# A change to a kernel

A Trainium2 kernel in raw Bass. Each change is traced through the code before it is run; then its result is given, and at the end why.

## The inputs

From the reference program:

~~~python
kernel_name = 'mk_gnn_resnorm_d1_gnn_r8_366a8a'
~~~

The reference program's inputs, by name, type and shape:

~~~text
x: float32 [6250, 256]
src: int32 [200000]
dst: int32 [200000]
edge_attr_16: float32 [200000, 16]
edge_attr_4: float32 [200000, 4]
L0_gnn_W_up0: float32 [64, 64]
L0_gnn_W_up1: float32 [64, 64]
L0_gnn_M1: float32 [16, 64]
L0_gnn_M2: float32 [64, 64]
L0_gnn_M3: float32 [64, 64]
L0_gnn_M4: float32 [64, 256]
L0_gnn_W_lin0: float32 [64, 64]
L0_gnn_W_lin1: float32 [64, 64]
L0_gnn_Wsc0: float32 [64, 64]
L0_gnn_Wsc1: float32 [64, 64]
L0_gnn_Wc0: float32 [64, 5]
L0_gnn_Wc1: float32 [64, 4]
L0_gnn_WB0: float32 [64, 64]
L0_gnn_WB1: float32 [64, 64]
L0_gnn_gamma0: float32 [64]
L0_gnn_beta0: float32 [64]
L0_gnn_gamma1: float32 [64]
~~~

## The kernel

This version passes the check below. Parts that the changes do not touch are left out, as marked.

~~~python
from contextlib import ExitStack
import concourse.bass as bass
from concourse import mybir
from concourse.alu_op_type import AluOpType as ALU
ACT = mybir.ActivationFunctionType
AX = mybir.AxisListType
F32 = mybir.dt.float32
I32 = mybir.dt.int32
BF16 = mybir.dt.bfloat16
P = 128
C = 64
J = 4
F = J * C
TG = 8
GE = TG * P
SLOTS = 4
BANKS = 4
CH = 2
STRIP = P // BANKS
NEAR = 24
REACH = 88
# ... lines 22 to 30 left out
    def __init__(self, nodes, edges):
        self.nodes = nodes
        self.edges = edges
        self.tiles = -(-(nodes + REACH) // (2 * P))
        self.half = self.tiles * P
        self.chunks = -(-self.tiles // CH)
        self.rows = 2 * self.half
        self.groups = SLOTS * (-(-edges // (GE * SLOTS)))
        self.edge_tiles = self.groups * TG
        self.padded_edges = self.groups * GE
        self.full_tiles = -(-edges // P)
        self.dump = self.rows
        self.sum_rows = self.rows + P
        self.rounds = self.groups // SLOTS
        self.early = self.tiles - LATE
        self.hand_tiles = self.rounds // TURN
        self.node_from = self.rounds - self.early
# ... lines 48 to 52 left out
    def __init__(self, misfit, misfit_made, patterns, copied, up_out, sz):
        self.misfit, self.misfit_made = misfit, misfit_made
        self.patterns, self.copied, self.up_out = patterns, copied, up_out
        self.tiles, self.chunks = sz.tiles, sz.chunks
        self.counts = {}
# ... lines 58 to 71 left out
def at_least(engine, semaphore, value):
    if isinstance(value, int) and value <= 0:
        return
    engine.wait_ge(semaphore, value)
# ... lines 76 to 108 left out
    last = count // 2 - 2
# ... lines 110 to 117 left out
def slot_of(i, u, ahead=0):
    return i + (u + ahead) // SLOTS, (u + ahead) % SLOTS
def build(nc, x_cm, edges_in, hand_in, dst_pt, dst_rows, first_dst, rbf_in, w_up_dram, table_dram, out, sz):
    G = sz.groups
    with ExitStack() as top:
        def sem(name):
            return top.enter_context(nc.semaphore(name))
        def keep(name, shape, dt=F32):
            return top.enter_context(nc.sbuf_tensor(name, shape, dt))
# ... lines 127 to 129 left out
        fold_halves = keep("fold_halves", [P, P])
        x = keep("x", [P, sz.tiles, J, P])
        sums = keep("sums", [P, 2, sz.rows])
        table = keep("table", [P, WEIGHT_COLUMNS])
        at = 0
        parts = {}
# ... lines 136 to 139 left out
        eps_col = keep("eps_col", [P, 1])
# ... lines 141 to 144 left out
        base_i = keep("base_i", [P, G], I32)
# ... lines 146 to 157 left out
        with ExitStack() as ctx:
            def sb(name, shape, dt=F32):
                return ctx.enter_context(nc.sbuf_tensor(name, shape, dt))
# ... lines 161 to 175 left out
            up_ps = [[ctx.enter_context(nc.psum_tensor(f"up_ps{s}_{q}", [P, J, 2, C], F32))
# ... lines 177 to 233 left out
            def _(dve):
# ... lines 235 to 295 left out
                for h in range(2):
                    dots = w_m4[:, h * F + 2 * C:h * F + 3 * C]
                    nc.vector.tensor_scalar(dots, dots, float(3.0 ** -0.5), None, ALU.mult).then_inc(dve_step, 1)
                dve.wait_ge(dve_step, 12 + 2 * (BANKS - 1))
# ... lines 300 to 302 left out
            def _(pe):
                pe.wait_ge(w_up_in, 16)
                def project(k):
# ... lines 306 to 309 left out
                    for q, t in enumerate(chunks[k]):
                        for j in range(J):
                            last = nc.tensor.matmul(up_ps[s][q][:, j, :, :], x[:, t, j, :],
                                                    w_up[:, min(j, 1), :], start=True, stop=True)
                        last.then_inc(up_done, 1)
                for k in range(len(chunks)):
                    project(k)
# ... lines 317 to 332 stand in the diff
    def tiles_of(g, b):
        return min(2, max(0, full(g) - first_tile(b)))
    w_m1, w_m2, w_m3, w_m4 = parts["w_m1"], parts["w_m2"], parts["w_m3"], parts["w_m4"]
    with ExitStack() as ctx:
        def sb(name, shape, dt=F32):
            return ctx.enter_context(nc.sbuf_tensor("near_" + name, shape, dt))
        def ps(name, shape):
            return ctx.enter_context(nc.psum_tensor("near_" + name, shape, F32))
        def sem(name):
            return ctx.enter_context(nc.semaphore("near_" + name))
        X = [sb(f"X{s}", [P, TG + (s == SLOTS - 1), F]) for s in range(SLOTS)]
        hand_idx = sb("hand_idx", [1, P], I32)
        hid = sb("hid", [P, 4 * P])
        node.b.append(hid[:, :].rearrange("p (j n) -> p j n", j=J))
        hid3 = [sb(f"hid3_{s}", [P, 4 * P]) for s in range(2)]
        prod = [sb(f"prod{s}", [P, TG, 8, C]) for s in range(2)]
        hot = [sb(f"hot{s}", [P, TG, 4, NEAR]) for s in range(2)]
        strips = [sb(f"strips{s}", [P, F]) for s in range(2)]
        shift = [sb(f"shift{s}", [P, REACH]) for s in range(2)]
# ... lines 352 to 360 stand in the diff
        mark_ps = ps("mark_ps", [P, 512])
        lanes = mark_ps[:, 0:REACH]
        marks = mark_ps[:, P:P + TG * NEAR].rearrange("p (t w) -> p t w", t=TG)
        acc = mark_ps[:, 3 * P:4 * P]
        gathered = [sem(f"gathered{s}") for s in range(SLOTS)]
        mm1, mm2, mm3, mm4 = sem("mm1"), sem("mm2"), sem("mm3"), sem("mm4")
# ... lines 367 to 370 left out
        summed, strips_out = sem("summed"), sem("strips_out")
# ... lines 372 to 426 left out
        def _(pe):
# ... lines 428 to 435 left out
            def in_cells(weights, done):
                clear(pe, cells_cleared)
                for q in range(2):
                    for h in range(2):
                        rows = slice(h * C, (h + 1) * C)
                        nc.tensor.matmul(hid_ps[q * C:(q + 1) * C, h, :], weights[rows, rows],
                                         hid[rows, q * 2 * P:(q + 1) * 2 * P], start=True, stop=True).then_inc(done, 1)
# ... lines 443 to 448 left out
            def layer4(g, u, r):
                if r == 0:
                    pe.wait_ge(act3, g + 1)
                for k in range(2):
# ... lines 453 to 464 stand in the diff
                    pe.wait_ge(hot_done, g + 1)
                    pe.wait_ge(prod_done, BANKS * g + sum(tiles_of(g, b) > 0 for b in range(BANKS)))
                    at_least(pe, strips_out, g)
                    at_least(pe, added, g)
                for c in range(4):
                    for b in range(BANKS):
                        if k >= tiles_of(g, b) and (k > 0 or c > 0):
                            continue
                        t = first_tile(b) + k
                        rows = slice(strip_of(b), strip_of(b) + NEAR)
                        if c == 0:
                            done = nc.tensor.matmul(strip_ps[rows, :, :], hot[u % 2][:, t, 0, :],
# ... lines 477 to 481 left out
                if k == 1:
                    done.then_inc(summed, 1)
            def to_nodes(g, u):
# ... lines 485 to 489 left out
                done.then_inc(shifted, 1)
            def step(i, u, k, m, r):
                g = SLOTS * i + u
                static = isinstance(g, int)
                ni, nu = slot_of(i, u, 1)
                ahead = not (static and g + 1 >= G)
                here = not (static and g >= G)
                if ahead:
                    if k is not None and u == 0:
                        at_least(pe, node.o_squared, k)
                    if k is not None and u == 1:
                        pe.wait_ge(node.sq_done, k + 1)
                    layer1(ni, nu)
                if not (static and g < 2):
# ... lines 504 to 530 stand in the diff
                layer2(0, 0)
                layer3(0, 0)
# ... lines 533 to 540 stand in the diff
                g = SLOTS * i + u
                out = (hid, hid, hid3[u % 2])[layer]
                act.wait_ge((mm1, mm2, mm3)[layer], (2, 4, 4)[layer] * (g + 1))
                if layer == 2:
                    at_least(act, mm4, BANKS * (g - 1))
                nc.scalar.activation(out[:, :].rearrange("p (r n) -> p r n", r=2), hid_ps, ACT.Silu).then_inc((act1, act2, act3)[layer], 1)
            def copy_strips(g, u):
                act.wait_ge(summed, g + 1)
                at_least(act, shifted, g - 1)
                nc.scalar.activation(strips[u % 2][:, :], sum_ps[:, 0:F], ACT.Copy).then_inc(strips_out, 1)
            def step(i, u, k, m, r):
                g = SLOTS * i + u
                static = isinstance(g, int)
                ni, nu = slot_of(i, u, 1)
                if not (static and g + 1 >= G):
                    silu(0, ni, nu)
                    silu(1, ni, nu)
# ... lines 558 to 564 stand in the diff
                if static and g == G - 1:
                    node.take(act, sz.early, 1, late_ps[sz.early], 0)
            with path.fast(act):
                path.begin(act)
                silu(0, 0, 0)
                silu(1, 0, 0)
# ... lines 571 to 578 stand in the diff
                dve.wait_ge(loaded[u], 16 * n_in * (i + 1))
                at_least(dve, hot_done, g)
                at_least(dve, summed, g - 1)
                nc.vector.tensor_tensor(marks, lanes[:, 0:NEAR].unsqueeze(1).to_broadcast([P, TG, NEAR]),
                                        rel[:, bass.ds(g * TG, TG)].unsqueeze(2).to_broadcast([P, TG, NEAR]),
                                        ALU.is_equal).then_inc(marked, 1)
                dve.wait_ge(marked, g + 1)
                nc.vector.tensor_tensor(hot[u % 2][:, :, :, :],
                                        marks.unsqueeze(2).to_broadcast([P, TG, 4, NEAR]),
                                        sh[u][:, :, :].unsqueeze(3).to_broadcast([P, TG, 4, NEAR]),
                                        ALU.mult).then_inc(hot_done, 1)
# ... lines 590 to 594 left out
            def products(g, i, u, m, r, b):
# ... lines 596 to 598 left out
                t = from_t = slice(first_tile(b), first_tile(b) + n)
                if b == 0:
                    turn = TG * TURN - (u == SLOTS - 1)
                    dve.wait_ge(gathered[u], 16 * (turn * m + TG * r + full(g) - in_hand(u, m, r)))
                    at_least(dve, summed, g - 1)
                if b == BANKS - 1 and in_hand(u, m, r):
# ... lines 605 to 611 stand in the diff
                for v in range(2):
                    done = nc.vector.tensor_tensor(prod[u % 2][:, t, 1 + 3 * v:4 + 3 * v, :],
                                                   tpw_ps[b][:, 0:n, 1 + v:2 + v, :].to_broadcast([P, n, 3, C]),
                                                   x1, ALU.mult)
                done.then_inc(prod_done, 1)
            def add_nodes(g):
                first = dve.value_load(base_i[0:1, bass.ds(g, 1)], min_val=0, max_val=sz.rows - REACH)
                here = sums[:, :, bass.ds(first, REACH)]
                dve.wait_ge(shifted, g + 1)
                at_least(dve, added, g)
                nc.vector.tensor_tensor(here, node_ps, here, ALU.add).then_inc(added, 1)
            def step(i, u, k, m, r):
                g = SLOTS * i + u
# ... lines 625 to 634 stand in the diff
                if here:
                    for b in range(BANKS):
# ... lines 637 to 659 stand in the diff
    reduce_lag = 2
    copy_lag = 2
    scatter_lag = 3
    w_m1, w_m2, w_m3, w_m4 = parts["w_m1"], parts["w_m2"], parts["w_m3"], parts["w_m4"]
    with ExitStack() as ctx:
        def sb(name, shape, dt=F32):
            return ctx.enter_context(nc.sbuf_tensor("any_" + name, shape, dt))
        def ps(name, shape):
            return ctx.enter_context(nc.psum_tensor("any_" + name, shape, F32))
        def sem(name):
            return ctx.enter_context(nc.semaphore("any_" + name))
        room = sums[:, :, :].rearrange("p b n -> p (b n)")
        each = TG * (C + F)
        X = [room[:, s * each:(s + 1) * each].rearrange("p (t f) -> p t f", t=TG) for s in range(SLOTS)]
        part = room[:, SLOTS * each:(SLOTS + 1) * each].rearrange("p (t k c) -> p t k c", t=TG, k=5)
        hid1 = sb("hid1", [P, 4 * P])
        hid2 = sb("hid2", [P, 4 * P])
        hid3 = [sb(f"hid3_{s}", [P, 4 * P]) for s in range(2)]
        scaled = [sb(f"scaled{s}", [P, TG, 2, C]) for s in range(2)]
# ... lines 679 to 686 left out
        before = sb("before", [P, TG, P], BF16)
# ... lines 688 to 696 left out
        hid_ps = [ps(f"hid_ps{b}", [P, 4 * P]) for b in range(2)]
        tpw_ps = [ps(f"tpw_ps{b}", [P, 2, J, C]) for b in range(4)]
# ... lines 699 to 705 left out
        mm4 = sem("mm4")
# ... lines 707 to 715 left out
        summed = sem("summed")
# ... lines 717 to 797 left out
            def layer4(g, u, q):
                if q == 0:
                    pe.wait_ge(act3, g + 1)
                at_least(pe, part_done, 4 * g - 4 + q + 1)
                nc.tensor.matmul(tpw_ps[q][:, :, :, :], hid3[u % 2][:, q * P:(q + 1) * P],
                                 w_m4[:, :], start=True, stop=True).then_inc(mm4, 1)
# ... lines 804 to 1019 left out
def collect(nc, block, path, sz, sums_dram, identity, sums, node):
    tiles = sz.rows // P
    with ExitStack() as ctx:
        def sem(name):
            return ctx.enter_context(nc.semaphore("collect_" + name))
        def ps(name, shape):
            return ctx.enter_context(nc.psum_tensor("collect_" + name, shape, F32))
        rows = [ctx.enter_context(nc.sbuf_tensor(f"collect_rows{s}", [P, F], F32)) for s in range(2)]
        turn_ps = [ps(f"turn_ps{s}", [P, 2, P]) for s in range(2)]
        tile_ps = ps("tile_ps", [P, 2, 2 * P])
        acc = ps("acc", [P, P])
# ... lines 1031 to 1033 left out
        def _(sp):
            def load(i, s):
                n = 2 * i + s
                at_least(sp, turned, n - 1)
                sp.dma_start(rows[s][:, :], sums_dram[bass.ds(n * P, P), :]).then_inc(rows_in[s], 16)
            with path.general(sp):
                in_pairs(sp, load, tiles)
                sp.wait_ge(node.o_squared, sz.tiles)
        @block.tensor
        def _(pe):
            def turn(i, s):
# ... lines 1045 to 1047 left out
                for b in range(2):
                    done = nc.tensor.transpose(turn_ps[s][:, b, :], rows[s][:, b * P:(b + 1) * P], identity[:, :])
                done.then_inc(turned, 1)
            with path.general(pe):
                in_pairs(pe, turn, tiles)
                pe.wait_ge(kept, tiles)
                for k in range(sz.tiles):
# ... lines 1055 to 1060 stand in the diff
                n = 2 * i + s
                act.wait_ge(turned, n + 1)
                nc.scalar.activation(sums[:, :, bass.ds(n * P, P)], turn_ps[s][:, :, :], ACT.Copy).then_inc(kept, 1)
            with path.general(act):
                in_pairs(act, keep, tiles)
                for k in range(sz.tiles):
                    node.take(act, k, 0, tile_ps, k)
                    node.give(act, k, 0, tile_ps)
# ... lines 1069 to 1081 stand in the diff
            return ctx.enter_context(nc.semaphore("node_" + name))
        self.nc, self.sums = nc, sums
        self.x = x
        self.w_lin = parts["w_lin"].rearrange("p (v c) -> p v c", v=3)
        self.w_self, self.w_back = (parts[name].rearrange("p (v c) -> p v c", v=2) for name in ("w_self", "w_back"))
        self.poly0, self.poly1 = parts["poly0"], parts["poly1"]
        self.a = [sb(f"a{s}", [P, J, P]) for s in range(2)]
# ... lines 1089 to 1100 stand in the diff
        nc = self.nc
        for j in range(J):
            for h in range(2):
                done = nc.tensor.matmul(bank[:, j // 2, j % 2 * P:(j % 2 + 1) * P], self.w_lin[:, (0, 1, 2, 1)[j], C - h * C:C - h * C + P],
                                        self.sums[:, j // 2, bass.ds(k * (2 * P) + h * P, P)],
                                        start=h == 0, stop=h == 1)
        done.then_inc(self.a_done, 1)
# ... lines 1108 to 1117 stand in the diff
    def contract(self, dve, k, s, acc, part):
        nc, step = self.nc, self.poly_step
        a0, a1, vv = self.a[s][:, 0, :], self.a[s][:, 1:4, :], self.vv[s][:, :]
        if part == 0:
            at_least(dve, self.b_done, 2 * k)
            dve.wait_ge(self.a_out, k + 1)
            nc.vector.tensor_scalar(acc, a0, self.poly1[:, 2:3], self.poly1[:, 1:2], ALU.mult,
                                    ALU.add).then_inc(step, 1)
        if part == 1:
            dve.wait_ge(step, 7 * k + 1)
            nc.vector.tensor_tensor(acc, acc, a0, ALU.mult).then_inc(step, 1)
            dve.wait_ge(self.sq_done, k + 1)
            nc.vector.tensor_reduce(vv, self.a_sq[s][:, :, :].rearrange("p j n -> p n j"), AX.X,
                                    ALU.add).then_inc(step, 1)
        if part == 2:
            dve.wait_ge(step, 7 * k + 3)
            nc.vector.scalar_tensor_tensor(out=acc, in0=vv, scalar=self.poly1[:, 3:4], in1=acc, op0=ALU.mult,
                                           op1=ALU.add).then_inc(step, 1)
        if part == 3:
            dve.wait_ge(step, 7 * k + 4)
            nc.vector.scalar_tensor_tensor(out=self.b[s][:, 1:4, :], in0=acc.unsqueeze(1).to_broadcast([P, 3, P]),
                                           scalar=self.poly1[:, 0:1], in1=a1, op0=ALU.add,
                                           op1=ALU.mult).then_inc(self.b_done, 1)
        if part == 4:
            dve.wait_ge(self.b_done, 2 * k + 1)
            nc.vector.tensor_scalar(acc, a0, self.poly0[:, 3:4], self.poly0[:, 1:2], ALU.mult,
                                    ALU.add).then_inc(step, 1)
        if part == 5:
            dve.wait_ge(step, 7 * k + 5)
            nc.vector.tensor_tensor(acc, acc, a0, ALU.mult).then_inc(step, 1)
        if part == 6:
            dve.wait_ge(step, 7 * k + 6)
            nc.vector.scalar_tensor_tensor(out=acc, in0=vv, scalar=self.poly0[:, 4:5], in1=acc, op0=ALU.mult,
                                           op1=ALU.add).then_inc(step, 1)
        if part == 7:
            dve.wait_ge(step, 7 * k + 7)
            nc.vector.scalar_tensor_tensor(out=acc, in0=acc, scalar=self.poly0[:, 0:1], in1=a0, op0=ALU.add,
                                           op1=ALU.mult).then_inc(self.acc_done, 1)
        if part == 8:
            dve.wait_ge(self.acc_done, k + 1)
            nc.vector.scalar_tensor_tensor(out=self.b[s][:, 0, :], in0=vv, scalar=self.poly0[:, 2:3], in1=acc,
                                           op0=ALU.mult, op1=ALU.add).then_inc(self.b_done, 1)
    def back(self, pe, k, s, bank):
        nc, here, b = self.nc, self.x[:, bass.ds(k, 1), :, :], self.b[s]
        pe.wait_ge(self.b_done, 2 * k + 2)
        for at, comps, v in ((bank[:, 0, 0:P], slice(0, 1), 0), (bank[:, 0, P:2 * P], slice(1, 2), 1),
                             (bank[:, 1, :], slice(2, 4), 1)):
# ... lines 1165 to 1186 stand in the diff
        def sb(name, shape, dt=F32):
            return ctx.enter_context(nc.sbuf_tensor("fin_" + name, shape, dt))
        def ps(name, shape):
# ... lines 1190 to 1204 stand in the diff
        sd = [sb(f"sd{s}", [P, Q, 2]) for s in range(2)]
        rs = [sb(f"rs{s}", [P, Q, 2]) for s in range(2)]
# ... lines 1207 to 1216 stand in the diff
        moments_cleared = sem("moments_cleared")
        y_done = sem("y_done")
        scaled = sem("scaled")
        y_out = [sem(f"y_out{s}") for s in range(2)]
        @block.sync
        def _(sp):
            for m, tiles in enumerate(batches):
# ... lines 1224 to 1226 left out
                             y[s][:, 0:len(tiles), :, :].rearrange("p q h f -> p (q h) f")).then_inc(y_out[s], 16)
            for s in range(2):
# ... lines 1229 to 1242 stand in the diff
                pe.wait_ge(z_done, 2 * (m + 1))
                for q, t in enumerate(tiles):
# ... lines 1245 to 1247 left out
                    for j in range(1, J):
                        last = nc.tensor.transpose(z_ps[s][q][:, j, :], z[s][:, q, j, :],
                                                   identity[:, :])
# ... lines 1251 to 1276 stand in the diff
                s, used = m % 2, len(tiles)
                act.wait_ge(mv_done, 2 * tiles.stop)
                nc.scalar.activation(sd[s][:, 0:used, :], mv[s][:, 0:used, :, 1], ACT.Sqrt,
                                     bias=eps_col[:, 0:1]).then_inc(sd_done, 1)
# ... lines 1281 to 1284 left out
                for q in range(used):
                    for h in range(2):
                        last = nc.scalar.activation(y[s][:, q, h, :].rearrange("p (j c) -> p j c", j=J),
                                                    z_ps[s][q][:, :, h * C:(h + 1) * C], ACT.Identity,
                                                    bias=nb[s][:, q, h:h + 1], scale=rs[s][:, q, h:h + 1])
                    last.then_inc(y_done, 1)
# ... lines 1291 to 1319 stand in the diff
                of = slice(tiles.start, tiles.stop)
                used = len(tiles)
                nc.vector.scalar_tensor_tensor(out=z[s][:, 0:used, 1, :], in0=o[:, 0, of, 1, :], scalar=gain[:, 3:4],
                                               in1=x[:, of, 1, :], op0=ALU.mult, op1=ALU.add).then_inc(z_done, 1)
                nc.vector.scalar_tensor_tensor(
# ... lines 1325 to 1327 left out
                    op1=ALU.add).then_inc(z_done, 1)
            def moments(m):
# ... lines 1330 to 1341 left out
            def scales(m):
# ... lines 1343 to 1348 left out
                nc.vector.scalar_tensor_tensor(out=nb[s][:, 0:used, :], in0=mv[s][:, 0:used, :, 0], scalar=-1.0,
                                               in1=rs[s][:, 0:used, :], op0=ALU.mult, op1=ALU.mult).then_inc(nb_done, 1)
# ... lines 1351 to 1358 left out
def lay_out_weights(w):
# ... lines 1360 to 1365 left out
    def scalar_vector(name):
        return np.concatenate([two_blocks(w[name + "0"]), two_blocks(w[name + "1"])], axis=1)
    def on_parity(name, parity):
        rows = np.zeros((2 * C, 3 * C), w[name].dtype)
        rows[parity * C:(parity + 1) * C, C:2 * C] = w[name]
# ... lines 1371 to 1377 stand in the diff
        "w_m2": two_blocks(w["M2"]), "w_m3": two_blocks(w["M3"]), "w_m4": two_blocks(m4),
        "poly0": np.tile(w["Wc0"], (2, 1)), "poly1": np.tile(w["Wc1"], (2, 1)), "affine": np.tile(affine, (2, 1)),
    }
    return scalar_vector("W_up"), np.concatenate([parts[name] for name, _width in WEIGHT_PARTS], axis=1)
def kernel(x, src, dst, edge_attr_16, edge_attr_4, **layer):
    import numpy as np
# ... lines 1384 to 1386 left out
    sz = Shapes(x.shape[0], src.shape[0])
# ... lines 1388 to 1418 left out
~~~

## The check

Each version is built for the chip and then run in the instruction-level simulator with its race detector on. The run must end, and the outputs must be finite and agree with the reference within bounds. A version can fail by a data race, a semaphore race, a deadlock, NaN or inf, wrong values, a read of memory that it has not written, or a refusal by the build. The simulator fills memory that was never written with NaN and refuses most reads of bytes that still belong to an earlier tile. The race detector takes semaphore waits and drains, with what follows from them, as order. Queue order serves between TensorE's matmuls and transposes, except in the row-tile case below; on another engine it does not order a compute instruction's write after an earlier compute instruction's read, whatever the distance. It also counts as data races, when nothing orders them, two engines on one PSUM bank and 32-partition quadrant, reads included; two matmuls from different row tiles of one tiling mode into one bank and quadrant; and two Pool instructions in which different Q7 cores both read or both write the same 16 partitions, the cores being counted from each operand's start partition. A wait on an engine's compute instruction covers its earlier compute instructions. Most reads of SBUF or PSUM bytes last written under another tensor's name are refused, padding included.

## Change 1, to the kernel above

~~~diff
--- before.py
+++ after.py
@@ -317,16 +317,16 @@
                 pe.wait_ge(far_made, 1)
                 nc.tensor.matmul(count_ps[:, :], ones[:, :], far[:, 0:1], start=True, stop=True).then_inc(counted, 1)
         path = Path(misfit, misfit_made, patterns, copied, up_out, sz)
-        node = NodeWork(nc, top, sz, x, sums, parts)
+        node = NodeWork(nc, top, sz, x, sums, parts, fold_halves)
         any_pool = edges_any(nc, block, path, sz, up_dram, sums_dram, dst_pt, dst_rows, load_edges, idx, sh, rbf,
                              loaded, parts, lane_col, base_i, sums)
         collect(nc, block, path, sz, sums_dram, identity, sums, node)
         edges_near(nc, block, path, sz, up_dram, hand_in, load_edges, idx, sh, rbf, loaded, parts, lane_row, rel, strip_at,
-                   base_i, sums, node)
+                   base_i, sums, eps_col, node)
         block.gpsimd(any_pool)
         finish(nc, block, sz, x, sums, out, identity, fold_halves, parts, eps_col, node)
 def edges_near(nc, block, path, sz, up_dram, hand_in, load_edges, idx, sh, rbf, loaded, parts, lane_row, rel, strip_at, base_i,
-               sums, node):
+               sums, eps_col, node):
     G = sz.groups
     def full(g):
         return min(TG, max(0, sz.full_tiles - g * TG)) if isinstance(g, int) else TG
@@ -352,9 +352,9 @@
         layers_ps = ps("layers_ps", [P, 2, 4 * P])
         hid_ps, tile_ps = layers_ps[:, :, 0:2 * P], layers_ps[:, :, 2 * P:4 * P]
         tpw_ps = [ps(f"tpw_ps{b}", [P, 2, J, C]) for b in range(BANKS)]
-        late_ps = {sz.early: hid_ps,
-                   sz.early + 1: tpw_ps[0][:, :, :, :].rearrange("p k j c -> p (k j c)").rearrange(
-                       "p (b n) -> p b n", b=2)}
+        product_banks = [bank[:, :, :, :].rearrange("p k j c -> p (k j c)") for bank in tpw_ps]
+        late_ps = {sz.early: hid_ps, sz.early + 1: product_banks[0].rearrange("p (b n) -> p b n", b=2)}
+        last_ps = product_banks[1][:, 0:P], product_banks[2][:, 0:3 * P].rearrange("p (j n) -> p j n", j=3)
         sum_ps = ps("sum_ps", [P, 512])
         strip_ps = sum_ps[:, 0:F].rearrange("p (j c) -> p j c", j=J)
         node_ps = sum_ps[:, F:F + 2 * REACH].rearrange("p (b n) -> p b n", b=2)
@@ -453,12 +453,14 @@
                     q = 2 * r + k
                     for h in range(2):
                         rows = slice(h * C, (h + 1) * C)
+                        if k >= tiles_of(g, 2 * r + h):
+                            continue
                         if k == 0:
                             at_least(pe, prod_done, BANKS * (g - 1) + 2 * r + h + 1)
                         done = nc.tensor.matmul(tpw_ps[2 * r + h][:, k, :, :],
                                                 hid3[u % 2][rows, q * P:(q + 1) * P],
                                                 w_m4[rows, h * F:(h + 1) * F], start=True, stop=True)
-                        if k == 1:
+                        if k == tiles_of(g, 2 * r + h) - 1:
                             done.then_inc(mm4, 1)
             def sum_strips(g, u, k):
                 if k == 0:
@@ -504,27 +506,30 @@
                     to_nodes(g - 2, u % 2)
                 if here:
                     layer4(g, u, 0)
+                    if not ahead:
+                        layer4(g, u, 1)
                 if ahead:
                     layer2(ni, nu)
                 if not (static and not 1 <= g <= G):
                     sum_strips(g - 1, (u - 1) % 2, 0)
                 if ahead:
                     layer3(ni, nu)
-                if here:
+                if here and ahead:
                     layer4(g, u, 1)
                 if k is not None and u in (0, SLOTS - 1) and ahead:
                     pe.wait_ge(act3, g + 2)
                 if k is not None and u == 0:
                     pe.wait_ge(added, g - 1)
                     node.linear(pe, k, 0, tile_ps)
-                if k is not None and u == SLOTS - 1:
+                if k is not None and u == SLOTS - 1 and ahead:
                     node.back(pe, k, 0, tile_ps)
                 if not (static and not 1 <= g <= G):
                     sum_strips(g - 1, (u - 1) % 2, 1)
                 if static and g == G - 1:
                     pe.wait_ge(added, G - 2)
-                    pe.wait_ge(node.o_squared, sz.early)
                     node.linear(pe, sz.early, 1, late_ps[sz.early])
+                if static and k == 0 and u == SLOTS - 1:
+                    node.centre_fold(pe, tile_ps)
             with path.fast(pe):
                 path.begin(pe)
                 layer1(0, 0)
@@ -533,8 +538,10 @@
                 run_steps(pe, step, sz, 2)
                 pe.wait_ge(added, G)
                 node.linear(pe, sz.early + 1, 0, late_ps[sz.early + 1])
+                pe.wait_ge(node.sq_done, sz.early + 1)
+                node.back(pe, sz.early - 1, 0, tile_ps)
                 node.back(pe, sz.early, 1, late_ps[sz.early])
-                node.back(pe, sz.early + 1, 0, late_ps[sz.early + 1])
+                node.back_apart(pe, sz.early + 1, 0, *last_ps)
         @block.scalar
         def _(act):
             def silu(layer, i, u):
@@ -558,7 +565,7 @@
                     silu(2, ni, nu)
                 if k is not None and u == 0:
                     node.take(act, k, 0, tile_ps, k)
-                if k is not None and u == SLOTS - 1:
+                if k is not None and u == SLOTS - 1 and not (static and g == G - 1):
                     node.give(act, k, 0, tile_ps)
                 if not (static and not 1 <= g <= G):
                     copy_strips(g - 1, (u - 1) % 2)
@@ -571,8 +578,10 @@
                 silu(2, 0, 0)
                 run_steps(act, step, sz, 1)
                 node.take(act, sz.early + 1, 0, late_ps[sz.early + 1], sz.early)
+                nc.scalar.activation(node.unused[:, :], eps_col[:, 0:1], ACT.Sqrt)
+                node.give(act, sz.early - 1, 0, tile_ps)
                 node.give(act, sz.early, 1, late_ps[sz.early])
-                node.give(act, sz.early + 1, 0, late_ps[sz.early + 1])
+                node.give_apart(act, sz.early + 1, 0, *last_ps)
         @block.vector
         def _(dve):
             def make_hot(g, i, u):
@@ -605,7 +614,7 @@
                     from_t = slice(TG - 2, TG + 1, 2)
                     for s in range(2):
                         dve.wait_ge(by_hand[s], 16 * hand_rows[s] * (m + 1))
-                dve.wait_ge(mm4, BANKS * g + b + 1)
+                dve.wait_ge(mm4, BANKS * g + sum(tiles_of(g, q) > 0 for q in range(b + 1)))
                 nc.vector.tensor_tensor(prod[u % 2][:, t, 0::7, :], tpw_ps[b][:, 0:n, 0::3, :],
                                         X[u][:, from_t, 0:C].unsqueeze(2).to_broadcast([P, n, 2, C]), ALU.mult)
                 x1 = X[u][:, from_t, C:F].rearrange("p t (k c) -> p t k c", k=3)
@@ -625,10 +634,10 @@
                 static = isinstance(g, int)
                 here = not (static and g >= G)
                 ni, nu = slot_of(i, u, 1)
-                if not (static and g < 2):
+                if not (static and (g < 2 or g == G - 1)):
                     add_nodes(g - 2)
                 if static and g == G:
-                    for part in range(9):
+                    for part in range(5):
                         node.contract(dve, sz.early, 1, acc, part)
                 if k is not None and u == 3:
                     node.contract(dve, k, 0, acc, 8)
@@ -637,23 +646,23 @@
                         products(g, i, u, m, r, b)
                         if k is not None and u in (1, 2):
                             node.contract(dve, k, 0, acc, BANKS * (u - 1) + b)
+                    if static and g == G - 2:
+                        add_nodes(g - 1)
                     make_shift(g, u)
-                if k is not None and u == 0 and not (static and k == 0):
-                    node.add_up(dve, k - 1)
                 if not (static and g + 1 >= G):
                     make_hot(g + 1, ni, nu)
             with path.fast(dve):
                 path.begin(dve)
                 nc.vector.memset(sum_ps[:, :], 0.0)
+                nc.vector.memset(node.moments[:, :, :], 0.0).then_inc(node.cleared, 1)
                 nc.vector.tensor_copy(lanes, lane_row[:, 0:REACH]).then_inc(ready, 1)
                 dve.wait_ge(ready, 1)
                 make_hot(0, 0, 0)
                 run_steps(dve, step, sz, 2)
-                node.add_up(dve, sz.early - 1)
+                for part in range(5, 9):
+                    node.contract(dve, sz.early, 1, acc, part)
                 for part in range(9):
                     node.contract(dve, sz.early + 1, 0, acc, part)
-                for k in range(sz.early, sz.tiles):
-                    node.add_up(dve, k)
 def edges_any(nc, block, path, sz, up_dram, sums_dram, dst_pt, dst_rows, load_edges, idx, sh, rbf, loaded, parts,
               lane_col, base_i, sums):
     G = sz.groups
@@ -1055,6 +1064,8 @@
                     at_least(pe, node.o_squared, k)
                     node.linear(pe, k, 0, tile_ps)
                     node.back(pe, k, 0, tile_ps)
+                    if k == 0:
+                        node.centre_fold(pe, tile_ps)
         @block.scalar
         def _(act):
             def keep(i, s):
@@ -1069,13 +1080,12 @@
         @block.vector
         def _(dve):
             with path.general(dve):
+                nc.vector.memset(node.moments[:, :, :], 0.0).then_inc(node.cleared, 1)
                 for k in range(sz.tiles):
                     for part in range(9):
                         node.contract(dve, k, 0, acc[:, :], part)
-                for k in range(sz.tiles):
-                    node.add_up(dve, k)
 class NodeWork:
-    def __init__(self, nc, ctx, sz, x, sums, parts):
+    def __init__(self, nc, ctx, sz, x, sums, parts, fold_halves):
         def sb(name, shape):
             return ctx.enter_context(nc.sbuf_tensor("node_" + name, shape, F32))
         def sem(name):
@@ -1089,12 +1099,17 @@
         self.a_sq = [sb(f"a_sq{s}", [P, 3, P]) for s in range(2)]
         self.vv = [sb(f"vv{s}", [P, P]) for s in range(2)]
         self.b = [sb("b0", [P, J, P])]
-        self.o0_sums = sb("o0_sums", [P, sz.tiles])
-        self.o1_squares = sb("o1_squares", [P, 2, sz.tiles])
+        self.moments = sb("moments", [P, 4, sz.tiles])
+        self.centre = sb("centre", [P, 1])
+        self.fold_halves = fold_halves
+        self.unused = sb("unused", [P, 1])
+        self.whole, rest = divmod(sz.nodes, 2 * P)
+        self.rest = [min(max(rest - h * P, 0), P) for h in range(2)]
         self.a_done, self.a_out, self.sq_done = sem("a_done"), sem("a_out"), sem("sq_done")
         self.poly_step, self.acc_done, self.b_done = sem("poly_step"), sem("acc_done"), sem("b_done")
         self.o_done, self.o_out, self.o_squared = sem("o_done"), sem("o_out"), sem("o_squared")
-        self.o_summed = sem("o_summed")
+        self.o_vectors, self.cleared = sem("o_vectors"), sem("cleared")
+        self.centre_folded, self.centre_made = sem("centre_folded"), sem("centre_made")
     def outputs(self, k):
         return self.sums[:, :, bass.ds(k * (2 * P), 2 * P)]
     def linear(self, pe, k, s, bank):
@@ -1108,10 +1123,9 @@
     def take(self, act, k, s, bank, before):
         nc = self.nc
         act.wait_ge(self.a_done, k + 1)
-        at_least(act, self.o_done, before)
+        at_least(act, self.b_done, 2 * before)
         nc.scalar.activation(self.a[s][:, :, :].rearrange("p (b e) n -> p b (e n)", b=2), bank[:, :, :],
                              ACT.Copy).then_inc(self.a_out, 1)
-        at_least(act, self.o_squared, before)
         nc.scalar.activation(self.a_sq[s][:, 0, :], bank[:, 0, P:2 * P], ACT.Square)
         nc.scalar.activation(self.a_sq[s][:, 1:3, :].rearrange("p e n -> p (e n)"), bank[:, 1, :],
                              ACT.Square).then_inc(self.sq_done, 1)
@@ -1165,22 +1179,61 @@
             nc.tensor.matmul(at, self.w_self[:, v, :], here[:, 0, comps, :], start=True, stop=False)
             done = nc.tensor.matmul(at, self.w_back[:, v, :], b[:, comps, :], start=False, stop=True)
         done.then_inc(self.o_done, 1)
+    def back_apart(self, pe, k, s, bank0, bank1):
+        nc, here, b = self.nc, self.x[:, bass.ds(k, 1), :, :], self.b[s]
+        nc.tensor.matmul(bank1, self.w_self[:, 1, :], here[:, 0, 1:4, :], start=True, stop=False)
+        nc.tensor.matmul(bank0, self.w_self[:, 0, :], here[:, 0, 0, :], start=True, stop=False)
+        pe.wait_ge(self.b_done, 2 * k + 1)
+        nc.tensor.matmul(bank1, self.w_back[:, 1, :], b[:, 1:4, :], start=False, stop=True).then_inc(self.o_vectors, 1)
+        pe.wait_ge(self.b_done, 2 * k + 2)
+        nc.tensor.matmul(bank0, self.w_back[:, 0, :], b[:, 0, :], start=False, stop=True).then_inc(self.o_done, 1)
+    def centre_fold(self, pe, bank):
+        pe.wait_ge(self.o_out, 1)
+        self.nc.tensor.matmul(bank[:, 0, 0:1], self.fold_halves[:, :], self.moments[:, 0, 0:1], start=True,
+                              stop=True).then_inc(self.centre_folded, 1)
+    def centre_make(self, act, bank):
+        act.wait_ge(self.centre_folded, 1)
+        self.nc.scalar.activation(self.centre[:, :], bank[:, 0, 0:1], ACT.Copy,
+                                  scale=-1.0 / (2 * P)).then_inc(self.centre_made, 1)
+        act.wait_ge(self.centre_made, 1)
+    def squares(self, act, k, scalars, bank):
+        nc = self.nc
+        if not (isinstance(k, int) and k >= self.whole):
+            return nc.scalar.activation(bank, scalars, ACT.Square, bias=self.centre[:, 0:1],
+                                        accum_out=self.moments[:, 1, bass.ds(k, 1)])
+        for h, n in enumerate(self.rest):
+            rows = slice(h * C, (h + 1) * C)
+            if n > 0:
+                done = nc.scalar.activation(bank[rows, 0:n], scalars[rows, 0:n], ACT.Square,
+                                            bias=self.centre[rows, 0:1], accum_out=self.moments[rows, 1, k:k + 1])
+        return done
     def give(self, act, k, s, bank):
-        nc = self.nc
+        nc, out = self.nc, self.outputs(k)
+        if isinstance(k, int) and k == 0:
+            act.wait_ge(self.cleared, 1)
         act.wait_ge(self.o_done, k + 1)
-        nc.scalar.activation(self.outputs(k), bank[:, :, :], ACT.Copy).then_inc(self.o_out, 1)
-        nc.scalar.activation(self.a_sq[s][:, 0, :], bank[:, 0, P:2 * P], ACT.Square,
-                             accum_out=self.o1_squares[:, 0, bass.ds(k, 1)])
-        nc.scalar.activation(self.a_sq[s][:, 1:3, :].rearrange("p e n -> p (e n)"), bank[:, 1, :], ACT.Square,
-                             accum_out=self.o1_squares[:, 1, bass.ds(k, 1)]).then_inc(self.o_squared, 1)
-    def add_up(self, dve, k):
-        dve.wait_ge(self.o_out, k + 1)
-        self.nc.vector.tensor_reduce(self.o0_sums[:, bass.ds(k, 1)], self.sums[:, 0, bass.ds(k * (2 * P), P)], AX.X,
-                                     ALU.add).then_inc(self.o_summed, 1)
+        nc.scalar.activation(out[:, 0, 0:P], bank[:, 0, 0:P], ACT.Copy, accum_out=self.moments[:, 0, bass.ds(k, 1)])
+        nc.scalar.activation(out[:, 0, P:2 * P], bank[:, 0, P:2 * P], ACT.Copy)
+        nc.scalar.activation(out[:, 1, :], bank[:, 1, :], ACT.Copy)
+        nc.scalar.activation(bank[:, 0, P:2 * P], bank[:, 0, P:2 * P], ACT.Square,
+                             accum_out=self.moments[:, 2, bass.ds(k, 1)])
+        nc.scalar.activation(bank[:, 1, :], bank[:, 1, :], ACT.Square,
+                             accum_out=self.moments[:, 3, bass.ds(k, 1)]).then_inc(self.o_out, 1)
+        if isinstance(k, int) and k == 0:
+            self.centre_make(act, bank)
+        self.squares(act, k, out[:, 0, 0:P], bank[:, 0, 0:P]).then_inc(self.o_squared, 1)
+    def give_apart(self, act, k, s, bank0, bank1):
+        nc, out = self.nc, self.outputs(k)
+        act.wait_ge(self.o_vectors, 1)
+        nc.scalar.activation(out[:, 0, P:2 * P], bank1[:, 0, :], ACT.Copy)
+        nc.scalar.activation(out[:, 1, :], bank1[:, 1:3, :].rearrange("p e n -> p (e n)"), ACT.Copy)
+        nc.scalar.activation(bank1, bank1, ACT.Square, accum_out=self.moments[:, 2, k:k + 1])
+        act.wait_ge(self.o_done, k + 1)
+        nc.scalar.activation(out[:, 0, 0:P], bank0, ACT.Copy, accum_out=self.moments[:, 0, k:k + 1])
+        self.squares(act, k, bank0, bank0).then_inc(self.o_squared, 1)
 def finish(nc, block, sz, x, sums, out, identity, fold_halves, parts, eps_col, node):
     Q = 2
     batches = [range(t, min(t + Q, sz.tiles)) for t in range(0, sz.tiles, Q)]
-    whole, rest = divmod(sz.nodes, 2 * P)
     affine = parts["affine"]
     o = sums[:, :, :].rearrange("p b (t e n) -> p b t e n", e=2, n=P)
     with ExitStack() as ctx:
@@ -1190,15 +1243,13 @@
             return ctx.enter_context(nc.psum_tensor("fin_" + name, shape, F32))
         def sem(name):
             return ctx.enter_context(nc.semaphore("fin_" + name))
-        squares = sb("squares", [P, sz.half])
-        unused = sb("unused", [P, 1])
         stat_ps = ps("stat_ps", [P, 4])
         total = sb("total", [P, 4])
-        mean = sb("mean", [P, 2])
-        power = sb("power", [P, 2])
+        mean = sb("mean", [P, 3])
+        power = sb("power", [P, 3])
         root = sb("root", [P, 2])
         gain = sb("gain", [P, 4])
-        shift = sb("shift", [P, 2])
+        shift = sb("shift", [P, 1])
         z = [sb(f"z{s}", [P, Q, J, P]) for s in range(2)]
         bn = [sb(f"bn{s}", [P, Q, 2, 6]) for s in range(2)]
         mv = [sb(f"mv{s}", [P, Q, 2, 2]) for s in range(2)]
@@ -1207,10 +1258,8 @@
         nb = [sb(f"nb{s}", [P, Q, 2]) for s in range(2)]
         y = [sb(f"y{s}", [P, Q, 2, F]) for s in range(2)]
         z_ps = [[ps(f"z_ps{s}_{q}", [P, J, P]) for q in range(Q)] for s in range(2)]
-        total0, mean_done, squares_done = sem("total0"), sem("mean_done"), sem("squares_done")
-        total3, stat_step = sem("total3"), sem("stat_step")
-        folded, power_done, root_done = sem("folded"), sem("power_done"), sem("root_done")
-        gain_step = sem("gain_step")
+        summed, folded, stat_step = sem("summed"), sem("folded"), sem("stat_step")
+        power_done, root_done, gain_step = sem("power_done"), sem("root_done"), sem("gain_step")
         z_done, z_turned = sem("z_done"), sem("z_turned")
         bn_step, mv_done, sd_done = sem("bn_step"), sem("mv_done"), sem("sd_done")
         rs_done, nb_done = sem("rs_done"), sem("nb_done")
@@ -1229,14 +1278,8 @@
                 sp.wait_ge(y_out[s], 16 * ((len(batches) + 1 - s) // 2))
         @block.tensor
         def _(pe):
-            pe.wait_ge(total0, 1)
-            nc.tensor.matmul(stat_ps[:, 0:1], fold_halves[:, :], total[:, 0:1], start=True,
-                             stop=True).then_inc(folded, 1)
-            pe.wait_ge(squares_done, 2)
-            pe.wait_ge(total3, 1)
-            pe.wait_ge(mean_done, 1)
-            nc.tensor.matmul(stat_ps[:, 1:4], fold_halves[:, :], total[:, 1:4], start=True,
-                             stop=True).then_inc(folded, 1)
+            pe.wait_ge(summed, 1)
+            nc.tensor.matmul(stat_ps[:, :], fold_halves[:, :], total[:, :], start=True, stop=True).then_inc(folded, 1)
             for m, tiles in enumerate(batches):
                 s = m % 2
                 pe.wait_ge(scaled, m + 1)
@@ -1251,26 +1294,14 @@
                     last.then_inc(z_turned, 1)
         @block.scalar
         def _(act):
-            nc.scalar.activation(unused[:, :], eps_col[:, 0:1], ACT.Sqrt)
-            act.wait_ge(mean_done, 1)
-            nc.scalar.activation(squares[:, 0:whole * P].rearrange("p (t n) -> p t n", n=P), o[:, 0, 0:whole, 0, :],
-                                 ACT.Square, bias=mean[:, 1:2], accum_out=total[:, 1:2]).then_inc(squares_done, 1)
-            act.wait_ge(total3, 1)
-            for h in range(2):
-                n = min(max(rest - h * P, 0), P)
-                if n > 0:
-                    rows = slice(h * C, (h + 1) * C)
-                    done = nc.scalar.activation(squares[rows, whole * P:whole * P + n], o[rows, 0, whole, 0, 0:n],
-                                                ACT.Square, bias=mean[rows, 1:2], accum_out=total[rows, 2:3])
-            done.then_inc(squares_done, 1)
             act.wait_ge(power_done, 2)
-            nc.scalar.activation(root[:, :], power[:, :], ACT.Sqrt, bias=eps_col[:, 0:1]).then_inc(root_done, 1)
+            nc.scalar.activation(root[:, :], power[:, 0:2], ACT.Sqrt, bias=eps_col[:, 0:1]).then_inc(root_done, 1)
             def scale_scalars(m):
                 tiles, s = batches[m], m % 2
                 at_least(act, z_turned, tiles.start - Q)
                 nc.scalar.activation(z[s][:, 0:len(tiles), 0, :], o[:, 0, tiles.start:tiles.stop, 0, :], ACT.Identity,
-                                     bias=shift[:, 1:2], scale=gain[:, 2:3]).then_inc(scaled, 1)
-            act.wait_ge(gain_step, 4)
+                                     bias=shift[:, 0:1], scale=gain[:, 2:3]).then_inc(scaled, 1)
+            act.wait_ge(gain_step, 3)
             for m in range(2):
                 scale_scalars(m)
             for m, tiles in enumerate(batches):
@@ -1291,29 +1322,29 @@
         @block.vector
         def _(dve):
             nodes = float(sz.nodes)
-            dve.wait_ge(node.o_summed, sz.tiles)
             dve.wait_ge(node.o_squared, sz.tiles)
-            nc.vector.tensor_reduce(total[:, 0:1], node.o0_sums[:, :], AX.X, ALU.add).then_inc(total0, 1)
-            nc.vector.tensor_reduce(total[:, 3:4], node.o1_squares[:, :, :], AX.XY, ALU.add)
-            nc.vector.memset(total[:, 2:3], 0.0).then_inc(total3, 1)
+            nc.vector.tensor_reduce(total[:, :], node.moments[:, :, :], AX.X, ALU.add).then_inc(summed, 1)
             dve.wait_ge(folded, 1)
-            nc.vector.tensor_scalar(mean[:, 0:1], stat_ps[:, 0:1], 1.0 / nodes, None, ALU.mult)
-            nc.vector.tensor_scalar(mean[:, 1:2], stat_ps[:, 0:1], -1.0 / nodes, None, ALU.mult).then_inc(mean_done, 1)
-            dve.wait_ge(folded, 2)
-            nc.vector.tensor_reduce(power[:, 0:1], stat_ps[:, 1:3], AX.X, ALU.add).then_inc(stat_step, 1)
-            nc.vector.tensor_scalar(power[:, 1:2], stat_ps[:, 3:4], 1.0 / (3 * nodes), None, ALU.mult).then_inc(power_done, 1)
+            nc.vector.scalar_tensor_tensor(out=mean[:, 0:1], in0=stat_ps[:, 0:1], scalar=1.0 / nodes,
+                                           in1=node.centre[:, :], op0=ALU.mult, op1=ALU.add).then_inc(stat_step, 1)
+            nc.vector.tensor_scalar(mean[:, 1:2], stat_ps[:, 0:1], -1.0 / nodes, None, ALU.mult)
+            nc.vector.tensor_scalar(power[:, 2:3], stat_ps[:, 1:2], 1.0 / nodes, None, ALU.mult)
+            nc.vector.tensor_reduce(mean[:, 2:3], stat_ps[:, 2:4], AX.X, ALU.add).then_inc(stat_step, 1)
             dve.wait_ge(stat_step, 1)
-            nc.vector.tensor_scalar(power[:, 0:1], power[:, 0:1], 1.0 / nodes, None, ALU.mult).then_inc(power_done, 1)
+            nc.vector.scalar_tensor_tensor(out=power[:, 0:1], in0=mean[:, 0:1], scalar=-1.0, in1=mean[:, 0:1],
+                                           op0=ALU.mult, op1=ALU.mult).then_inc(stat_step, 1)
+            dve.wait_ge(stat_step, 2)
+            nc.vector.tensor_scalar(power[:, 1:2], mean[:, 2:3], 1.0 / (3 * nodes), None,
+                                    ALU.mult).then_inc(power_done, 1)
+            dve.wait_ge(stat_step, 3)
+            nc.vector.tensor_tensor(power[:, 0:1], power[:, 0:1], power[:, 2:3], ALU.add).then_inc(power_done, 1)
             dve.wait_ge(root_done, 1)
             nc.vector.reciprocal(gain[:, 0:2], root[:, :]).then_inc(gain_step, 1)
             dve.wait_ge(gain_step, 1)
-            nc.vector.tensor_tensor(gain[:, 2:3], gain[:, 0:1], affine[:, 0:1], ALU.mult)
-            nc.vector.tensor_tensor(gain[:, 3:4], gain[:, 1:2], affine[:, 2:3], ALU.mult).then_inc(gain_step, 1)
+            nc.vector.tensor_tensor(gain[:, 2:4], gain[:, 0:2], affine[:, 0:2], ALU.mult).then_inc(gain_step, 1)
             dve.wait_ge(gain_step, 2)
-            nc.vector.tensor_tensor(shift[:, 0:1], mean[:, 1:2], gain[:, 2:3], ALU.mult).then_inc(gain_step, 1)
-            dve.wait_ge(gain_step, 3)
-            nc.vector.tensor_tensor(shift[:, 1:2], shift[:, 0:1], affine[:, 1:2], ALU.add).then_inc(gain_step, 1)
-            dve.wait_ge(gain_step, 4)
+            nc.vector.scalar_tensor_tensor(out=shift[:, :], in0=mean[:, 1:2], scalar=gain[:, 2:3], in1=affine[:, 2:3],
+                                           op0=ALU.mult, op1=ALU.add).then_inc(gain_step, 1)
             def residual(m):
                 tiles, s = batches[m], m % 2
                 at_least(dve, z_turned, tiles.start - Q)
@@ -1371,7 +1402,7 @@
         return rows
     w_lin = np.concatenate([on_parity("W_lin0", 0), on_parity("W_lin1", 1), on_parity("W_lin1", 0)], axis=1)
     m4 = np.concatenate([w["M4"][:, part * C:(part + 1) * C] for part in (0, 2, 3, 1)], axis=1)
-    affine = np.stack([w["gamma0"], w["beta0"], w["gamma1"]], axis=1)
+    affine = np.stack([w["gamma0"], w["gamma1"], w["beta0"]], axis=1)
     parts = {
         "w_lin": w_lin, "w_self": scalar_vector("Wsc"), "w_back": scalar_vector("WB"),
         "w_m1": np.tile(two_blocks(w["M1"]), (SLOTS, 1)),
~~~

### Trace

1. Hunks in order.
- `NodeWork` gets `fold_halves`; `edges_near` gets `eps_col`.
- `last_ps` names parts of banks `tpw_ps[1]` and `tpw_ps[2]`.
- `layer4` skips empty tiles and moves its `mm4` increment.
- The PE step issues `layer4(g,u,1)` earlier in the last group, omits `back` for the last early tile, drops an `o_squared` wait and adds `centre_fold`.
- The PE tail now runs `linear(early+1)`, then `back(early-1)`, `back(early)`, `back_apart(early+1)`.
- The ACT step and tail follow that move and add a Sqrt into `unused`.
- DVE: new `mm4` threshold, moved `add_nodes`, split `contract(early)`, `add_up` removed, memset of `moments`.
- `collect`: `centre_fold`, memset, `add_up` gone.
- `NodeWork`: `moments`, `centre`, new semaphores; `take` waits on `b_done` instead of `o_done`/`o_squared`; `give` squares in place in PSUM.
- `finish`: one fold, new mean/power/gain/shift arithmetic, `affine` reordered.

2. Do the `mm4` counts agree? For a full group, `tiles_of` is 2 for each bank, so the increments come at k=1, four per group, and `products` b waits for 4g+b+1. With a last group of one tile, bank 0 increments at k=0 and the others are skipped; the wait is 4g+1. If a pair of banks held 2 and 1 tiles, the k=0 matmul of the second would increment before the k=1 matmul of the first, and `products` could pass early. That depends on the edge count and is not worked out here, so it stays open.

3. Is the new `moments` storage written before it is read? DVE memsets all of it and increments `cleared`; `give(0)` waits for `cleared`. `finish` waits for `o_squared` at `sz.tiles`, and that wait covers earlier ACT instructions, `centre` included. Row 3 of the last tile, never written by `give_apart`, keeps the memset zero. That closes.

4. Does `centre_fold` deadlock? In `give(0)` ACT increments `o_out` on its fifth activation, then waits for `centre_folded`. PE waits for `o_out` 1 after `sum_strips`, and the `layer3` that ACT needed was issued earlier in that step. Both proceed. The fold overwrites `bank[:,0,0:1]`, and `squares` takes its input from `out` in SBUF, so the lost column does no harm. Whether k is a Python integer in round 0 rests on `run_steps`, which is left out.

5. Is the statistic right? `centre` is −c, from the sum of both halves over 256 nodes. `mean[:,0]` = total/n − c, `power[:,0]` = −(mean−c)² + E[(o−c)²], the variance. `mean[:,1]` is −mean. `affine` is now gamma0, gamma1, beta0; `gain[:,2:4]` uses columns 0:2 and `shift` uses column 2. The values agree. Each `scalar_tensor_tensor` has at most one PSUM tensor.

6. The removed `o_done` wait. Old `take` had `at_least(act, self.o_done, before)`, which stood before `a_out`. For the last tile, `before` is `sz.early`, so ACT waited until `back(early-1)` was complete, and `contract(early+1)` waited for `a_out` early+2. What orders DVE's rewrite of `b[0]` now?

For an ordinary tile k, `linear(k)` is queued on PE after `back(k-1)`. `take` waits for `a_done` k+1, and TensorE completes matmuls in order, so the reads of `b[0]` by `back(k-1)` are covered. That closes for the middle trips.

7. The tail differs. PE issues `linear(early+1)`, with `a_done` reaching early+2, then waits for `sq_done` early+1, and only then issues `back(pe, sz.early - 1, 0, tile_ps)`. That call has s=0 and reads `self.b[0]` in its `w_back` matmuls.

On ACT, `take(early+1, 0, ..., sz.early)` waits for `a_done` early+2 and `b_done` 2·early. The latter counts `contract` parts 3 and 8 of tiles 0 to early−1, which are writes, not PE reads. It then raises `a_out` to early+2 and `sq_done` to early+2. No `o_done` wait is in this chain.

8. DVE then runs `contract(dve, sz.early + 1, 0, acc, part)`. Part 0 waits for `b_done` 2(early+1) and `a_out` early+2. Part 1 waits for `step` and `sq_done`. Part 2 waits for `step`. Part 3 waits for `step` 7k+4 and writes `self.b[0][:, 1:4, :]`. Part 8 writes `self.b[0][:, 0, :]`.

Taking early=18 as a sample, PE `back(17)` reads `b[0]` and increments `o_done` to 18, while DVE `contract(19)` overwrites `b[0]`. Could another DVE wait imply `o_done` 18? The `b_done` and `step` increments come from DVE itself, and `a_out`/`sq_done` lead back only to `linear(19)`, which precedes `back(17)` on PE. A wait on `linear(19)` covers earlier PE work, not later. Nothing orders this write after that read. Tile `early` uses slot 1, so the pair is exactly `early-1` and `early+1` on slot 0.

9. In-place squares in `give`. `nc.scalar.activation(out[:, 0, P:2 * P], bank[:, 0, P:2 * P], ACT.Copy)` reads the bank, and two instructions later an activation writes `bank[:, 0, P:2 * P]`. `bank[:, 1, :]` is read by a Copy and rewritten likewise, and `give_apart` copies `bank1` and then squares it in place. No wait stands between, for any k. The Trainium skill's VectorE and PSUM pages describe the ACT queue as strict FIFO, yet the check says that off TensorE queue order does not order a write after an earlier read, whatever the distance. For k=0 the bank 0 scalars are covered by the `centre_made` wait, but the vector columns are not. This is a second unordered pair, met from the first tile onward.

10. Remaining places. The fold of four columns waits for `summed`, and the removed `o_summed` has no printed waiter left. `give_apart` reads `tpw_ps[1]` and `tpw_ps[2]` after the `added` G wait, so `products` is finished there. The growth in SBUF is small, and the `squares` buffer is gone.

11. Weighing: the in-place squares in `give` are unordered against the preceding copies on every schedule and are met first. The `b[0]` overwrite by `contract(early+1)` against `back(early-1)` is an independent cross-engine race. No deadlock or refusal shows in the printed lines. The forecast is that the race detector reports a data race.

Verdict before the run: it fails with a data race (chance of passing: 10 in 100).

### Result

The version failed with a data race.

~~~text
RaceCondition: Single-core race (core 0)
READ(sums) without proper synchronization with prior op WRITE(sums) which is Activation instruction #501, but this READ is only synchronized with Activation instructions through #500.
Prior Instruction I-15691 : ACT Activation out=[dt.float32@sums_set:R[Activation_tmp_15685][[12800, 128], [1, 128]], dt.float32@node_moments_set:R[Activation_tmp_15689][[100, 128], [1, 1]]] in=[dt.float32@near_layers_ps_set+256:[[1024, 128], [1, 128]], 0, 1, 0] func=ActivationFunctionType.Copy 
Current Instruction I-15726 : ACT Activation out=[dt.float32@near_layers_ps_set+256:[[1024, 128], [1, 128]], dt.float32@node_moments_set:R[Activation_tmp_15724][[100, 128], [1, 1]]] in=[dt.float32@sums_set:R[Activation_tmp_15685][[12800, 128], [1, 128]], dt.float32@node_centre_set:[[1, 128], [1, 1]], 1, 0] func=ActivationFunctionType.Square  update:S[node_o_squared]++1
~~~

## Trying a fix

The message concerns `sums`, read and written by ACT. Activation #501, I-15691, is the first Copy of `give`, which writes `out[:, 0, 0:P]`. I-15726 is the Square in `squares`, which reads it back, but it is ordered only through #500. The change passes SBUF `scalars`; for static k = 0 alone the `centre_made` wait covers it. A wait on the last Copy must stand before the squares; it also orders the in-place writes after the copies' reads, in `give_apart` too. Counting it on `o_out` moves the `centre_fold` threshold to 2. Two tail slips remain: step 8's `b[0]` overwrite needs `o_done`, and `back(early)` writes `hid_ps`, in the banks that `give(early-1)` uses through `tile_ps`, without waiting for `o_squared`.

~~~diff
--- before.py
+++ after.py
@@ -541,4 +541,5 @@
                 pe.wait_ge(node.sq_done, sz.early + 1)
                 node.back(pe, sz.early - 1, 0, tile_ps)
+                pe.wait_ge(node.o_squared, sz.early)
                 node.back(pe, sz.early, 1, late_ps[sz.early])
                 node.back_apart(pe, sz.early + 1, 0, *last_ps)
@@ -662,4 +663,5 @@
                 for part in range(5, 9):
                     node.contract(dve, sz.early, 1, acc, part)
+                dve.wait_ge(node.o_done, sz.early)
                 for part in range(9):
                     node.contract(dve, sz.early + 1, 0, acc, part)
@@ -1189,5 +1191,5 @@
         nc.tensor.matmul(bank0, self.w_back[:, 0, :], b[:, 0, :], start=False, stop=True).then_inc(self.o_done, 1)
     def centre_fold(self, pe, bank):
-        pe.wait_ge(self.o_out, 1)
+        pe.wait_ge(self.o_out, 2)
         self.nc.tensor.matmul(bank[:, 0, 0:1], self.fold_halves[:, :], self.moments[:, 0, 0:1], start=True,
                               stop=True).then_inc(self.centre_folded, 1)
@@ -1215,5 +1217,6 @@
         nc.scalar.activation(out[:, 0, 0:P], bank[:, 0, 0:P], ACT.Copy, accum_out=self.moments[:, 0, bass.ds(k, 1)])
         nc.scalar.activation(out[:, 0, P:2 * P], bank[:, 0, P:2 * P], ACT.Copy)
-        nc.scalar.activation(out[:, 1, :], bank[:, 1, :], ACT.Copy)
+        nc.scalar.activation(out[:, 1, :], bank[:, 1, :], ACT.Copy).then_inc(self.o_out, 1)
+        act.wait_ge(self.o_out, 2 * k + 1)
         nc.scalar.activation(bank[:, 0, P:2 * P], bank[:, 0, P:2 * P], ACT.Square,
                              accum_out=self.moments[:, 2, bass.ds(k, 1)])
@@ -1227,8 +1230,12 @@
         act.wait_ge(self.o_vectors, 1)
         nc.scalar.activation(out[:, 0, P:2 * P], bank1[:, 0, :], ACT.Copy)
-        nc.scalar.activation(out[:, 1, :], bank1[:, 1:3, :].rearrange("p e n -> p (e n)"), ACT.Copy)
+        nc.scalar.activation(out[:, 1, :], bank1[:, 1:3, :].rearrange("p e n -> p (e n)"),
+                             ACT.Copy).then_inc(self.o_out, 1)
+        act.wait_ge(self.o_out, 2 * k + 1)
         nc.scalar.activation(bank1, bank1, ACT.Square, accum_out=self.moments[:, 2, k:k + 1])
         act.wait_ge(self.o_done, k + 1)
-        nc.scalar.activation(out[:, 0, 0:P], bank0, ACT.Copy, accum_out=self.moments[:, 0, k:k + 1])
+        nc.scalar.activation(out[:, 0, 0:P], bank0, ACT.Copy,
+                             accum_out=self.moments[:, 0, k:k + 1]).then_inc(self.o_out, 1)
+        act.wait_ge(self.o_out, 2 * k + 2)
         self.squares(act, k, bank0, bank0).then_inc(self.o_squared, 1)
 def finish(nc, block, sz, x, sums, out, identity, fold_halves, parts, eps_col, node):
~~~

Every square now follows a wait on the last copy, which covers the reads and the write of `sums`. Each `give` adds two to `o_out`, so 2k + 1 and the last 2k + 2 are reachable. `back(early-1)` precedes both new tail waits and needs neither, so no cycle forms. The risks are left-out users of `o_out` and the `mm4` order that step 2 left open. These weigh less than the closed orderings. Chance of passing: 77 in 100.

The patched version passed the check.

The run confirms that the patched version passes, not each hunk; it was not run on a chip. The patch cures the reported pair. For that pair, "must stand before the squares" is too strong: the wait could stand just before the scalar square alone. For k above 0, squaring from `bank[:, 0, 0:P]` would remove the read of `sums`, but its in-place write would follow the first Copy's read of the bank with no wait between. The first form was not run. The `o_squared` wait holds `back(early)` behind `give(early-1)`. Step 2's uneven banks stay unmended.

## Why change 1 failed

The deciding rule comes from the message: a read needs a synchronized earlier write, even on one engine. Before the change `give` did no such read; the scalar squares ran in `finish`, behind `mean_done`.

Harm on a chip is unclear. The Trainium skill's VectorE page measured stale same-engine reads between consecutive operations, which one intervening DVE operation removes; here four ScalarE activations intervene.

The trace in hindsight. The forecast outcome, a data race, came by a wrong cause. Step 4 came closest: "takes its input from `out` in SBUF, so the lost column does no harm". The value claim holds, but the order of that read after the Copy was not asked; beyond k = 0 nothing gave it.

Step 11 is false where it says of the in-place squares that they "are met first". Those of the vector columns stand between the two instructions of the reported pair, and the run went past them without a report. The patched version orders them with a wait. Step 9 also names a wrong page: the Trainium skill's TensorE and PSUM pages, rather than its VectorE page, call the ACT queue strict FIFO.

Steps 6 to 8 name another race, on `b[0]`, that holds by the printed waits; the run stopped before it could be reported, and the patched version closes it with a wait on `o_done`. The trace did not ask about `give(early-1)` and `back(early)`, which share PSUM banks in the tail. Step 2's doubt about uneven banks stays open, and `run_steps` is left out.

To carry over. When a change makes an engine reread bytes that it has itself written, look for a wait on that write, or on a later compute instruction of the same engine, or for an explicit drain, for every loop index and not only for the special first one.
